# A change to a kernel

A Trainium2 kernel in Tile for eight cores. Each change is traced through the code before it is run; then its result is given, and at the end why.

## The inputs

From the reference program:

~~~python
kernel_name = 'mk_prb_d1_jaxref_r8_953e90'
~~~

The reference program's inputs, by name, type and shape, before any split over the cores:

~~~text
L0_attn_x: bfloat16 [8, 512, 128]
L0_attn_Wq: bfloat16 [128, 128]
L0_attn_bq: bfloat16 [128]
L0_attn_Wk: bfloat16 [128, 128]
L0_attn_bk: bfloat16 [128]
L0_attn_Wv: bfloat16 [128, 128]
L0_attn_bv: bfloat16 [128]
L0_attn_Wpos: bfloat16 [128, 128]
L0_attn_Wf: bfloat16 [128, 128]
L0_attn_bf: bfloat16 [128]
L0_attn_u: bfloat16 [16, 8]
L0_attn_v: bfloat16 [16, 8]
L0_attn_gamma: bfloat16 [128]
L0_attn_beta: bfloat16 [128]
L0_ffn_W13: bfloat16 [8, 128, 688]
L0_ffn_W2: bfloat16 [8, 344, 128]
L0_ffn_Wr: bfloat16 [128, 8]
~~~

## The kernel

This version passes the check below.

~~~python
import math
import ml_dtypes
import numpy as np
from concourse import bass, mybir
BF = mybir.dt.bfloat16
F32 = mybir.dt.float32
A = mybir.AluOpType
AF = mybir.ActivationFunctionType
AX = mybir.AxisListType
S, D, H, HD, E, F = 512, 128, 16, 8, 8, 344
EPS = 1e-5
SCALE = 1.0 / math.sqrt(128.0)
LO, HI = 1e-26, 1e26
N1 = 2
def input_shard_spec():
    return {"L0_attn_x": (("core_a", "core_b", "hbm"), None, None)}
def _tables():
    w = 1.0 / 10000.0 ** (np.arange(0.0, D, 2.0) / D)
    w2 = np.concatenate([w, w])[:, None]
    m = np.arange(S)[None, :]
    c_tab = np.cos((S - 1 - m) * w2)
    s_tab = np.sin((S - 1 - m) * w2)
    def pe(pos):
        return np.concatenate([np.sin(pos * w[:, None]), np.cos(pos * w[:, None])], 0)
    sel = np.zeros((128, 4, 144))
    for s in range(4):
        for b in range(4):
            h = 4 * b + s
            for c in range(8):
                sel[32 * b + c, s, 8 * h + c] = 1
            sel[32 * b + 8, s, 128 + h] = 1
    keep = np.ones((128, 64))
    keep[127, 48:] = 0
    p = np.arange(128)[:, None]
    c = np.arange(128)[None, :]
    mask_u = (p >= c).astype(np.float32)
    slot = np.concatenate([((p // 8) % 4 == s) for s in range(4)] + [(p // 8 == h) for h in range(16)], 1)
    iota = np.tile(np.arange(8.0), (128, 4))
    parts = dict(
        ident=np.eye(128), slot=slot, iota=iota,
        c0=c_tab[:, :256], s0=s_tab[:, :256], c1=c_tab[:, 256:], s1=s_tab[:, 256:],
        pl=pe(m), pu=pe(m - S), mu=mask_u, keep=keep, sel=sel.reshape(128, -1),
    )
    off, at = {}, 0
    for k, v in parts.items():
        off[k] = (at, at + v.shape[1])
        at += v.shape[1]
    return np.concatenate(list(parts.values()), 1).astype(ml_dtypes.bfloat16), off
def kernel(tc, ins, outs):
    nc = tc.nc
    out = outs[0]
    g = {k.replace("L0_", "").replace("attn_", "").replace("ffn_", ""): v for k, v in ins.items()}
    consts, off = _tables()
    cd = nc.inline_tensor(consts, name="k_consts")
    early = off["c0"][0]
    with tc.sbuf_pool(name="sb", bufs=1) as sb, tc.sbuf_pool(name="wk", bufs=3) as wk, tc.sbuf_pool(
        name="ep", bufs=8
    ) as ep, tc.psum_pool(name="ps", bufs=1) as ps:
        def bank(tag, dt=F32, n=512):
            return ps.tile([128, n], dt, tag=tag, bufs=6 if tag == "sc" else 1, name=tag)
        dmy = sb.tile([128, 2], F32, name="dmy")
        nc.vector.memset(dmy[:], 1.0)
        nc.scalar.activation(out=dmy[:, 1:2], in_=dmy[:, 0:1], func=AF.Sqrt)
        rows = sb.tile([8, 128], BF, name="rows")
        nc.vector.memset(rows[:], 0.0)
        rows2 = sb.tile([2, 128], BF, name="rows2")
        ones = sb.tile([128, 512], BF, name="ones")
        nc.vector.memset(ones[:], 1.0)
        x = sb.tile([128, 4, 128], BF, name="x")
        nc.sync.dma_start(out=x[:], in_=g["x"][0, :, :].rearrange("(p t) d -> p t d", t=4))
        ct = sb.tile([128, consts.shape[1]], BF, name="ct")
        nc.scalar.dma_start(out=ct[:, 0:early], in_=cd[:, 0:early])
        wr = sb.tile([128, 8], BF, name="wr")
        wqkv = sb.tile([128, 3, 128], BF, name="wqkv")
        w13 = sb.tile([128, E, 2 * F], BF, name="w13")
        wpos = sb.tile([128, 128], BF, name="wpos")
        wpv = g["Wpos"].rearrange("(w two) c -> two w c", two=2)
        w2 = sb.tile([128, E, 3, 128], BF, name="w2")
        wf = sb.tile([128, 128], BF, name="wf")
        def row(t, i, n, eng):
            src = g[n]
            src = src[:, :].flatten() if len(src.shape) == 2 else src[:]
            eng.dma_start(out=t[i : i + 1, :], in_=src.rearrange("(a b) -> a b", a=1))
        nc.scalar.dma_start(out=wqkv[:, 0, :], in_=g["Wq"][:, :])
        for i, n in enumerate(("bq", "u", "v", "gamma", "beta")):
            row(rows, i, n, nc.sync)
        nc.scalar.dma_start(out=wr[:], in_=g["Wr"][:, :])
        nc.sync.dma_start(out=wpos[0:64, :], in_=wpv[0, :, :])
        nc.sync.dma_start(out=wpos[64:128, :], in_=wpv[1, :, :])
        nc.sync.dma_start(out=ct[:, early : off["pl"][0]], in_=cd[:, early : off["pl"][0]])
        nc.sync.dma_start(out=w13[:, 0:1, :], in_=g["W13"][0:1, :, :].rearrange("e p f -> p e f"))
        nc.sync.dma_start(out=wqkv[:, 1, :], in_=g["Wk"][:, :])
        nc.sync.dma_start(out=wqkv[:, 2, :], in_=g["Wv"][:, :])
        nc.sync.dma_start(out=w13[:, 1:N1, :], in_=g["W13"][1:N1, :, :].rearrange("e p f -> p e f"))
        for e0, e1 in ((0, N1), (N1, E)):
            for k in range(3):
                n = 128 if k < 2 else 88
                nc.sync.dma_start(
                    out=w2[0:n, e0:e1, k, :],
                    in_=g["W2"][e0:e1, 128 * k : 128 * k + n, :].rearrange("e p d -> p e d"),
                )
            if e0 == 0:
                nc.sync.dma_start(out=ct[:, off["pl"][0] :], in_=cd[:, off["pl"][0] :])
                for i, n in enumerate(("bv", "bf")):
                    row(rows2, i, n, nc.sync)
                nc.sync.dma_start(out=wf[:], in_=g["Wf"][:, :])
        nc.sync.dma_start(out=w13[:, N1:E, :], in_=g["W13"][N1:E, :, :].rearrange("e p f -> p e f"))
        def c_(k):
            return ct[:, off[k][0] : off[k][1]]
        ident = c_("ident")
        slot0 = off["slot"][0]
        pl, pu = c_("pl"), c_("pu")
        muu = c_("mu").bitcast(mybir.dt.uint16)
        va_ = sb.tile([128, 4, 16, 32], BF, name="vaug")
        nc.gpsimd.memset(va_[:], 0.0)
        nc.gpsimd.memset(va_[:, :, :, 8:9], 1.0)
        rp = sb.tile([128, 16, 513], BF, name="rp")
        nc.gpsimd.memset(rp[:, :, 512:513], 0.0)
        zT = sb.tile([128, 513], BF, name="zT")
        nc.gpsimd.memset(zT[:, 512:513], 0.0)
        st = sb.tile([128, 4, 6], F32, name="st")
        mv = sb.tile([128, 4, 2], F32, name="mv")
        for t in range(4):
            nc.vector.bn_stats(st[:, t, :], x[:, t, :])
        for t in range(4):
            nc.vector.bn_aggr(mv[:, t, :], st[:, t, :])
        va = sb.tile([128, 2, 4], F32, name="va")
        nc.vector.tensor_scalar(out=va[:, 0, :], in0=mv[:, :, 1], scalar1=EPS, scalar2=None, op0=A.add)
        nc.vector.tensor_scalar(
            out=va[:, 1, :], in0=mv[:, :, 1], scalar1=1.0 + EPS, scalar2=EPS * EPS, op0=A.mult, op1=A.add
        )
        rstd = sb.tile([128, 2, 4], F32, name="rstd")
        nc.scalar.activation(out=va[:], in_=va[:], func=AF.Sqrt)
        nc.scalar.activation(out=dmy[:, 1:2], in_=va[:, 0, 0:1], func=AF.Silu)
        nc.vector.reciprocal(rstd[:], va[:])
        xn = sb.tile([128, 4, 128], BF, name="xn")
        z = sb.tile([128, 4, 128], BF, name="z")
        for dst, i in ((z, 1), (xn, 0)):
            for t in range(4):
                nc.vector.tensor_scalar(
                    out=dst[:, t, :], in0=x[:, t, :], scalar1=mv[:, t, 0:1], scalar2=rstd[:, i, t : t + 1],
                    op0=A.subtract, op1=A.mult,
                )
        xT = sb.tile([128, 512], BF, name="xT")
        xnT = sb.tile([128, 512], BF, name="xnT")
        def transposed(src, tag):
            p = ps.tile([128, 512], BF, tag=tag, bufs=6 if tag == "sc" else 1, name="tp")
            for t in range(4):
                nc.tensor.transpose(p[:, 128 * t : 128 * t + 128], src[:, t, :], ident)
            return p
        lg = bank("ud")
        def p_logits():
            for t in range(4):
                nc.tensor.matmul(
                    lg[:, 8 * t : 8 * t + 8], lhsT=xT[:, 128 * t : 128 * t + 128], rhs=wr[:], start=True, stop=True
                )
            nc.tensor.matmul(lg[:, 32:40], lhsT=ones[:, 0:128], rhs=wr[:], start=True, stop=True)
        col = sb.tile([128, 8], F32, name="col")
        col2 = sb.tile([128, 2], F32, name="col2")
        betac = sb.tile([128, 1], BF, name="betac")
        wg = sb.tile([128, 3, 128], BF, name="wg")
        bias = sb.tile([128, 2], F32, name="bias")
        tmpb = sb.tile([128, 1], F32, name="tmpb")
        bvt = sb.tile([128, 1], BF, name="bvt")
        dg = sb.tile([128, 3, 128], BF, name="dg")
        wpt = sb.tile([128, 256], BF, name="wpt")
        wps = sb.tile([128, 16, 256], BF, name="wps")
        zb = sb.tile([128, 1], F32, name="zb")
        zb16 = sb.tile([128, 1], BF, name="zb16")
        kb16 = sb.tile([128, 1], BF, name="kb16")
        kb = sb.tile([128, 1], F32, name="kb")
        qu = sb.tile([128, 512], BF, name="qu")
        qv = sb.tile([128, 512], BF, name="qv")
        kmat = sb.tile([128, 512], BF, name="kmat")
        km = sb.tile([128, 4, 512], BF, name="km")
        qss = sb.tile([128, 512], F32, name="qss")
        sdg = sb.tile([128, 64], F32, name="sdg")
        vss = sb.tile([128, 512], BF, name="vss")
        z4 = zT[:, 0:512].rearrange("k (p t) -> k t p", t=4)
        z41 = zT[:, 1:513].rearrange("k (p t) -> k t p", t=4)
        def p_z():
            nc.scalar.activation(
                out=z4, in_=transposed(z, "sc")[:].rearrange("k (t p) -> k t p", t=4), func=AF.Identity, accum_out=zb[:]
            )
            nc.vector.tensor_scalar(out=zb16[:], in0=zb[:], scalar1=-1.0 / S, scalar2=None, op0=A.mult)
        def p_cols():
            cp = ps.tile([128, 8], BF, tag="sc", bufs=6, name="cp")
            nc.tensor.transpose(cp[:], rows[:], ident[0:8, 0:8])
            nc.vector.tensor_copy(out=col[:], in_=cp[:])
            nc.vector.tensor_copy(out=betac[:], in_=col[:, 4:5])
            nc.vector.tensor_scalar(out=wg[:, 0, :], in0=wqkv[:, 0, :], scalar1=col[:, 3:4], scalar2=None, op0=A.mult)
            bp = bank("sc")
            nc.tensor.matmul(bp[:, 0:1], lhsT=wqkv[:, 0, :], rhs=betac[:], start=True, stop=True)
            nc.vector.tensor_tensor(out=tmpb[:], in0=bp[:, 0:1], in1=col[:, 0:1], op=A.add)
            nc.vector.tensor_scalar(out=bias[:, 0:2], in0=col[:, 1:3], scalar1=tmpb[:], scalar2=None, op0=A.add)
        def p_cols2():
            cp = ps.tile([128, 2], BF, tag="sc", bufs=6, name="cp2")
            nc.tensor.transpose(cp[:], rows2[:], ident[0:2, 0:2])
            nc.vector.tensor_copy(out=col2[:], in_=cp[:])
            bp = bank("sc")
            nc.tensor.matmul(bp[:, 1:2], lhsT=wqkv[:, 2, :], rhs=betac[:], start=True, stop=True)
            nc.vector.tensor_tensor(out=bvt[:], in0=bp[:, 1:2], in1=col2[:, 0:1], op=A.add)
            nc.vector.tensor_scalar(out=dg[:, 1, :], in0=ident, scalar1=col2[:, 1:2], scalar2=None, op0=A.mult)
        def p_wpos():
            wp = ps.tile([128, 128], BF, tag="sc", bufs=6, name="wp")
            nc.tensor.transpose(wp[:], wpos[:], ident)
            nc.vector.tensor_copy(out=wpt[:, 0:128], in_=wp[:])
            nc.vector.tensor_scalar(out=wpt[:, 128:192], in0=wp[:, 64:128], scalar1=-1.0, scalar2=None, op0=A.mult)
            nc.vector.tensor_copy(out=wpt[:, 192:256], in_=wp[:, 0:64])
        def p_wps(h):
            nc.gpsimd.tensor_scalar(
                out=wps[:, h, :], in0=wpt[:], scalar1=ct[:, slot0 + 4 + h : slot0 + 5 + h], scalar2=0.0,
                op0=A.mult, op1=A.add,
            )
        def p_q():
            pr = bank("sc")
            nc.tensor.matmul(pr[:], lhsT=wg[:, 0, :], rhs=zT[:, 0:512], start=True, stop=True)
            nc.scalar.activation(out=qv[:], in_=pr[:], func=AF.Identity, bias=bias[:, 1:2])
            nc.scalar.activation(out=qu[:], in_=pr[:], func=AF.Identity, bias=bias[:, 0:1])
        def p_kb():
            nc.vector.tensor_scalar(out=wg[:, 1:3, :], in0=wqkv[:, 1:3, :], scalar1=col[:, 3:4], scalar2=None, op0=A.mult)
            kp = bank("ud")
            nc.tensor.matmul(kp[:, 0:1], lhsT=wg[:, 1, :], rhs=zb16[:], start=True, stop=True)
            nc.vector.tensor_copy(out=kb16[:], in_=kp[:, 0:1])
            nc.vector.tensor_copy(out=kb[:], in_=kb16[:])
        def p_k():
            pr = bank("sc")
            nc.tensor.matmul(pr[:], lhsT=wg[:, 1, :], rhs=zT[:, 0:512], start=True, stop=True)
            nc.scalar.activation(out=kmat[:], in_=pr[:], func=AF.Identity, bias=kb[:])
        def p_km(s):
            nc.gpsimd.tensor_scalar(
                out=km[:, s, :], in0=kmat[:], scalar1=ct[:, slot0 + s : slot0 + s + 1], scalar2=0.0,
                op0=A.mult, op1=A.add,
            )
        def p_v():
            vp = bank("sc")
            for t in range(4):
                nc.tensor.matmul(
                    vp[:, 128 * t : 128 * t + 128], lhsT=zT[:, 128 * t : 128 * t + 128], rhs=wg[:, 2, :],
                    start=True, stop=True,
                )
            nc.scalar.copy(va_[:, :, :, 0:8], vp[:].rearrange("p (t h d) -> p t h d", t=4, d=8))
        def p_sq():
            nc.vector.tensor_scalar(out=dg[:, 0, :], in0=ident, scalar1=bias[:, 0:1], scalar2=None, op0=A.mult)
            nc.vector.tensor_scalar(out=dg[:, 2, :], in0=ident, scalar1=kb[:], scalar2=None, op0=A.mult)
            qs = bank("rv")
            for t in range(4):
                o = qs[:, 128 * t : 128 * t + 128]
                nc.tensor.matmul(o, lhsT=z4[:, t, :], rhs=wg[:, 0, :], start=True, stop=False)
                nc.tensor.matmul(o, lhsT=ones[:, 0:128], rhs=dg[:, 0, :], start=False, stop=True)
            nc.vector.tensor_copy(out=qss[:], in_=qs[:])
        def p_sk():
            ks = bank("rv")
            for t in range(4):
                nc.tensor.matmul(
                    ks[:, 128 * t : 128 * t + 128], lhsT=z41[:, t, :], rhs=wg[:, 1, :], start=True, stop=False
                )
                nc.tensor.matmul(
                    ks[:, 128 * t : 128 * t + 128], lhsT=ones[:, 0:128], rhs=dg[:, 2, :], start=False, stop=True
                )
            nc.vector.tensor_tensor(out=qss[:], in0=ks[:], in1=qss[:], op=A.mult)
            nc.vector.tensor_reduce(
                out=sdg[:], in_=qss[:].rearrange("p (h d) -> p h d", d=8), axis=AX.X, op=A.add
            )
        def p_sv():
            vs = bank("sc")
            for t in range(4):
                nc.tensor.matmul(
                    vs[:, 128 * t : 128 * t + 128], lhsT=z41[:, t, :], rhs=wg[:, 2, :], start=True, stop=True
                )
            nc.vector.tensor_copy(out=vss[:], in_=vs[:])
        def rotate(h, eng):
            tt = wk.tile([128, 2, 2, 256], BF, name="tt")
            for i in range(2):
                r = bank("sc")
                for k in range(2):
                    nc.tensor.matmul(
                        r[:, 256 * k : 256 * k + 256],
                        lhsT=wps[:, h, 128 * k : 128 * k + 128],
                        rhs=qv[:, 256 * i : 256 * i + 256],
                        start=True,
                        stop=True,
                    )
                nc.vector.tensor_tensor(
                    out=tt[:, i].rearrange("p k c -> p (k c)"),
                    in0=r[:],
                    in1=ct[:, off["c0"][0] + 512 * i : off["c0"][0] + 512 * i + 512],
                    op=A.mult,
                )
            eng.tensor_tensor(
                out=rp[:, h, 0:512].rearrange("p (i c) -> p i c", i=2), in0=tt[:, :, 0, :], in1=tt[:, :, 1, :], op=A.add
            )
        xcs = {}
        def scaled(e, tag):
            cb = ps.tile([128, 2, 512], BF, tag=tag, bufs=6 if tag == "sc" else 1, name="cb")
            for k in range(2):
                for t in range(4):
                    nc.tensor.transpose(
                        cb[:, k, 128 * t : 128 * t + 128], cw[:, t, e + k : e + k + 1].to_broadcast([128, 128]), ident
                    )
            xc = sb.tile([128, 2, 512], BF, name=f"xc{e}")
            nc.vector.tensor_tensor(
                out=xc[:], in0=cb[:],
                in1=xnT[:].rearrange("p (a c) -> p a c", a=1).to_broadcast([128, 2, 512]), op=A.mult,
            )
            xcs[e], xcs[e + 1] = xc[:, 0, :], xc[:, 1, :]
        def hidden1(e, f, t0, nt):
            n = 128 if f < 2 else 88
            c0, c1 = 128 * t0, 128 * (t0 + nt)
            h1 = bank("sc")
            nc.tensor.matmul(
                h1[0:n, 0 : c1 - c0], lhsT=w13[:, e, 128 * f : 128 * f + n], rhs=xnT[:, c0:c1], start=True, stop=True
            )
            sl = wk.tile([128, 512], BF, name="sl", bufs=4)
            nc.scalar.activation(out=sl[0:n, 0 : c1 - c0], in_=h1[0:n, 0 : c1 - c0], func=AF.Silu)
            return sl
        def hidden3(e, f, t0, nt, sl, copy=False):
            n = 128 if f < 2 else 88
            c0, c1 = 128 * t0, 128 * (t0 + nt)
            cn = c1 - c0
            h3 = bank("sc")
            nc.tensor.matmul(
                h3[0:n, 0:cn], lhsT=w13[:, e, F + 128 * f : F + 128 * f + n], rhs=xcs[e][:, c0:c1],
                start=True, stop=True,
            )
            hh = wk.tile([128, 512], BF, name="hh", bufs=4)
            if copy:
                h3s = wk.tile([128, 512], BF, name="h3s")
                nc.scalar.copy(h3s[0:n, 0:cn], h3[0:n, 0:cn])
                h3 = h3s
            nc.vector.tensor_tensor(out=hh[0:n, 0:cn], in0=h3[0:n, 0:cn], in1=sl[0:n, 0:cn], op=A.mult)
            return hh
        def ffn(e0, e1, y, between, middle={}, depth=2, halves=0, start=0, upto=None, hs=None):
            todo = [(e, f, 0, 4) for e in range(e0, e1 - halves) for f in range(3)]
            for t0 in (0, 2) if halves else ():
                todo += [(e, f, t0, 2) for e in range(e1 - halves, e1) for f in range(3)]
            put = []
            for i, (e, f, t0, nt) in enumerate(todo):
                put += [(i, t) for t in range(t0, t0 + nt)]
            def where(t):
                return (y[t // 2], t % 2) if halves else (y, t)
            ends = {}
            for i, t in put:
                k = t // 2 if halves else 0
                ends.setdefault(k, [(i, t), None])[1] = (i, t)
            hs = {} if hs is None else hs
            for i in range(start, len(todo) + depth if upto is None else upto):
                if i < len(todo):
                    sl = hidden1(*todo[i])
                    for fn in middle.get(i, ()):
                        fn()
                    hs[i] = hidden3(*todo[i], sl, copy=i > 3 and i % 3 == 2 and todo[i][3] == 4)
                j = i - depth
                if j >= 0:
                    e, f, t0, nt = todo[j]
                    n = 128 if f < 2 else 88
                    hh = hs.pop(j)
                    for t in range(t0, t0 + nt):
                        yb_, k = where(t)
                        first, last = ends[t // 2 if halves else 0]
                        nc.tensor.matmul(
                            yb_[:, 128 * k : 128 * k + 128],
                            lhsT=hh[0:n, 128 * (t - t0) : 128 * (t - t0) + 128],
                            rhs=w2[0:n, e, f, :],
                            start=(j, t) == first,
                            stop=(j, t) == last,
                            skip_group_check=True,
                        )
                for fn in between.get(i, ()):
                    fn()
            return hs
        cw = sb.tile([128, 4, 8], BF, name="cw")
        def p_route():
            swr = sb.tile([128, 8], F32, name="swr")
            nc.vector.tensor_copy(out=swr[:], in_=lg[:, 32:40])
            ms = sb.tile([128, 4, 8], F32, name="ms")
            nc.vector.tensor_tensor(
                out=ms[:],
                in0=mv[:, :, 0:1].to_broadcast([128, 4, 8]),
                in1=swr[:].rearrange("p (a e) -> p a e", a=1).to_broadcast([128, 4, 8]),
                op=A.mult,
            )
            lc = sb.tile([128, 4, 8], F32, name="lc")
            nc.vector.tensor_tensor(
                out=lc[:], in0=lg[:, 0:32].rearrange("p (t e) -> p t e", t=4), in1=ms[:], op=A.subtract
            )
            mx = sb.tile([128, 4, 8], F32, name="mx")
            mi = sb.tile([128, 4, 8], mybir.dt.uint32, name="mi")
            for t in range(4):
                nc.vector.max(mx[:, t, :], lc[:, t, :])
            for t in range(4):
                nc.vector.max_index(mi[:, t, :], mx[:, t, :], lc[:, t, :])
            dl = sb.tile([128, 4], F32, name="dl")
            nc.vector.tensor_tensor(out=dl[:], in0=mx[:, :, 0], in1=mx[:, :, 1], op=A.subtract)
            nc.vector.tensor_tensor(out=dl[:], in0=dl[:], in1=rstd[:, 0, :], op=A.mult)
            th = sb.tile([128, 4], F32, name="th")
            nc.scalar.activation(out=th[:], in_=dl[:], func=AF.Tanh, scale=0.5)
            mif = sb.tile([128, 4, 2], F32, name="mif")
            nc.vector.tensor_copy(out=mif[:], in_=mi[:, :, 0:2])
            cwp = sb.tile([128, 2, 4, 8], F32, name="cwp")
            for k in range(2):
                nc.vector.tensor_tensor(
                    out=cwp[:, k],
                    in0=c_("iota").rearrange("p (t e) -> p t e", t=4),
                    in1=mif[:, :, k : k + 1].to_broadcast([128, 4, 8]),
                    op=A.is_equal,
                )
            w12 = sb.tile([128, 4, 2], F32, name="w12")
            nc.vector.tensor_scalar(out=w12[:, :, 0], in0=th[:], scalar1=0.5, scalar2=0.5, op0=A.mult, op1=A.add)
            nc.vector.tensor_scalar(out=w12[:, :, 1], in0=th[:], scalar1=-0.5, scalar2=0.5, op0=A.mult, op1=A.add)
            for k in range(2):
                nc.vector.tensor_tensor(
                    out=cwp[:, k], in0=cwp[:, k], in1=w12[:, :, k : k + 1].to_broadcast([128, 4, 8]), op=A.mult
                )
            nc.vector.tensor_tensor(out=cw[:], in0=cwp[:, 0], in1=cwp[:, 1], op=A.add)
        def rot_half(h, i, tt, tag):
            r = bank(tag)
            for k in range(2):
                nc.tensor.matmul(
                    r[:, 256 * k : 256 * k + 256],
                    lhsT=wps[:, h, 128 * k : 128 * k + 128],
                    rhs=qv[:, 256 * i : 256 * i + 256],
                    start=True,
                    stop=True,
                )
            nc.vector.tensor_tensor(
                out=tt[:, i].rearrange("p k c -> p (k c)"),
                in0=r[:],
                in1=ct[:, off["c0"][0] + 512 * i : off["c0"][0] + 512 * i + 512],
                op=A.mult,
            )
        avs, es = [], {}
        def values(s):
            av = bank("rv")
            for J in range(4):
                for B in range(4):
                    nc.tensor.matmul(
                        av[32 * B : 32 * B + 32, :],
                        lhsT=va_[:, J, 4 * B + s, :],
                        rhs=es[4 * s + J][:, B, :],
                        start=J == 0,
                        stop=J == 3,
                        tile_position=(0, 32 * B),
                        skip_group_check=True,
                    )
            a = sb.tile([128, 512], BF, name=f"avs{s}")
            (nc.scalar.copy if s == 3 else nc.vector.tensor_copy)(a[:], av[:])
            avs.append(a)
        def quad(n, fills):
            s, J = divmod(n, 4)
            scs = []
            ud = bank("ud")
            ee = ep.tile([128, 4, 512], BF, name="ee")
            es[n] = ee
            c0 = max(0, 128 * J - 1)
            c1 = 128 * J + 127
            lo = 1 if J == 0 else 0
            ks = slice(128 * J, 128 * J + 128)
            tt = wk.tile([128, 2, 2, 256], BF, name="tt") if s < 3 else None
            hr = 4 * J + s + 1
            place = {} if s == 3 else {-1: 0, 3: 1}
            if s in (1, 2) and J == 1:
                place = {0: 0, 3: 1}
            if -1 in place:
                rot_half(hr, 0, tt, "sc" if n == 0 else "rv")
            for B in range(4):
                nc.tensor.matmul(
                    ud[:, 128 * B + lo : 128 * B + 128], lhsT=pu[:, ks],
                    rhs=rp[:, 4 * B + s, 128 * J + lo : 128 * J + 128],
                    start=True, stop=True, skip_group_check=True,
                )
            for B in range(4):
                h = 4 * B + s
                sc = bank("sc")
                scs.append(sc)
                if J:
                    nc.tensor.matmul(
                        sc[:, 0:c0], lhsT=pu[:, ks], rhs=rp[:, h, 1 : 128 * J],
                        start=True, stop=False, skip_group_check=True,
                    )
                nc.tensor.matmul(
                    sc[:, c0:512], lhsT=pl[:, ks], rhs=rp[:, h, c0:512],
                    start=J == 0, stop=False, skip_group_check=True,
                )
                nc.vector.copy_predicated(sc[:, c0:c1], muu[:, lo:128], ud[:, 128 * B + lo : 128 * B + 128])
                if B in fills:
                    fills[B]()
                if B in place:
                    rot_half(hr, place[B], tt, "sc" if place[B] else "rv")
            if s < 3:
                (nc.vector if J == 3 else nc.gpsimd).tensor_tensor(
                    out=rp[:, hr, 0:512].rearrange("p (i c) -> p i c", i=2),
                    in0=tt[:, :, 0, :], in1=tt[:, :, 1, :], op=A.add,
                )
            if s and J == 0:
                values(s - 1)
            for B in range(4):
                nc.tensor.matmul(
                    scs[B][:],
                    lhsT=km[32 * B : 32 * B + 32, s, ks],
                    rhs=qu[32 * B : 32 * B + 32, :],
                    start=False,
                    stop=True,
                    tile_position=(32 * B, 0),
                    skip_group_check=True,
                )
            for B in range(4):
                nc.scalar.activation(out=ee[:, B, :], in_=scs[B][:], func=AF.Exp, scale=SCALE)
            for b in range(0, 4, 4 if n < 15 else 2):
                b1 = b + 4 if n < 15 else b + 2
                nc.gpsimd.affine_select(
                    out=ee[:, b:b1, c0:c1], in_=ee[:, b:b1, c0:c1], pattern=[[0, b1 - b], [-1, 128 - lo]],
                    compare_op=A.not_equal, fill=0.0, base=-lo, channel_multiplier=1,
                )
        w = sb.tile([128, 4, 16], BF, name="w")
        wv = sb.tile([128, 4, 144], BF, name="wv")
        def p_w():
            nc.scalar.activation(out=w[:].rearrange("p t h -> p (t h)"), in_=sdg[:], func=AF.Exp, scale=SCALE)
            nc.vector.tensor_tensor(
                out=wv[:, :, 128:144], in0=w[:], in1=c_("keep").rearrange("p (t h) -> p t h", t=4), op=A.mult
            )
            nc.vector.tensor_tensor(
                out=wv[:, :, 0:128].rearrange("p t (h d) -> p t h d", d=8),
                in0=vss[:].rearrange("p (t h d) -> p t h d", t=4, d=8),
                in1=wv[:, :, 128:144].rearrange("p t (h a) -> p t h a", a=1).to_broadcast([128, 4, 16, 8]),
                op=A.mult,
            )
        at = sb.tile([128, 4, 128], BF, name="at")
        aT = sb.tile([128, 512], BF, name="aT")
        ok = sb.tile([128, 4, 16], BF, name="ok")
        cnt = sb.tile([1, 1], F32, name="cnt")
        flag = sb.tile([1, 1], mybir.dt.int32, name="flag")
        yb = sb.tile([128, 512], F32, name="yb")
        mines = [sb.tile([128, 256], BF, name=f"mine{i}") for i in range(2)]
        everys = [sb.tile([128, 8, 256], BF, name=f"every{i}") for i in range(2)]
        def p_tk(i):
            tk = bank("rv")
            for k in range(2):
                t = 2 * i + k
                o = tk[:, 144 * k : 144 * k + 144]
                nc.tensor.matmul(o, lhsT=ident, rhs=wv[:, t, :], start=True, stop=False)
                for s in range(4):
                    nc.tensor.matmul(
                        o,
                        lhsT=avs[s][:].rearrange("k (p t) -> k t p", t=4)[:, t, :],
                        rhs=ct[:, off["sel"][0] + 144 * s : off["sel"][0] + 144 * s + 144],
                        start=False,
                        stop=s == 3,
                    )
            tkv = tk[:, 0:288].rearrange("p (t c) -> p t c", t=2)
            sums = tkv[:, :, 128:144]
            low = sb.tile([128, 2, 16], F32, name=f"low{i}")
            nc.vector.tensor_scalar(out=low[:], in0=sums, scalar1=LO, scalar2=None, op0=A.is_ge)
            nc.vector.scalar_tensor_tensor(
                out=ok[:, 2 * i : 2 * i + 2, :], in0=sums, scalar=HI, in1=low[:], op0=A.is_le, op1=A.mult
            )
            rc = sb.tile([128, 2, 16], F32, name=f"rc{i}")
            nc.vector.reciprocal(rc[:], tkv[:, :, 128:144])
            nc.vector.tensor_tensor(
                out=at[:, 2 * i : 2 * i + 2, :].rearrange("p t (h d) -> p t h d", d=8),
                in0=tkv[:, :, 0:128].rearrange("p t (h d) -> p t h d", d=8),
                in1=rc[:].rearrange("p t (h a) -> p t h a", a=1).to_broadcast([128, 2, 16, 8]),
                op=A.mult,
            )
        def p_flag():
            fp = bank("rv")
            nc.tensor.matmul(
                fp[0:1, 0:64], lhsT=ones[:, 0:1], rhs=ok[:].rearrange("p t h -> p (t h)"), start=True, stop=True
            )
            nc.vector.tensor_reduce(out=cnt[:], in_=fp[0:1, 0:64], axis=AX.X, op=A.min)
            nc.vector.tensor_scalar(out=flag[:], in0=cnt[:], scalar1=127.5, scalar2=None, op0=A.is_lt)
        def p_aT():
            nc.scalar.copy(aT[:], transposed(at, "rv")[:])
        def p_out():
            fo = bank("rv")
            for t in range(4):
                o = fo[:, 128 * t : 128 * t + 128]
                nc.tensor.matmul(o, lhsT=aT[:, 128 * t : 128 * t + 128], rhs=wf[:], start=True, stop=True)
            nc.vector.tensor_tensor(out=yb[:], in0=fo[:], in1=ya[:], op=A.add)
        def exact():
            with tc.For_i(0, 16, 1) as h:
                qm = wk.tile([128, 512], BF, name="qm", bufs=1)
                nc.vector.tensor_scalar(
                    out=qm[:], in0=qu[:], scalar1=ct[:, bass.ds(h + (slot0 + 4), 1)], scalar2=None, op0=A.mult
                )
                rh = wk.tile([128, 513], BF, name="rh", bufs=1)
                nc.vector.tensor_copy(out=rh[:], in_=rp[:, bass.ds(h, 1), :].rearrange("p a c -> p (a c)"))
                vh = wk.tile([128, 4, 8], BF, name="vh", bufs=1)
                nc.vector.tensor_copy(
                    out=vh[:], in_=va_[:, :, bass.ds(h, 1), 0:8].rearrange("p t a d -> p t (a d)")
                )
                oh = wk.tile([128, 4, 8], BF, name="oh", bufs=1)
                q4 = qm[:].rearrange("k (p t) -> k t p", t=4)
                l4 = rh[:, 0:512].rearrange("k (p t) -> k t p", t=4)
                u4 = rh[:, 1:513].rearrange("k (p t) -> k t p", t=4)
                for t in range(4):
                    best = None
                    for lhsT, rhs, op, base, sign in (
                        (l4, pl, A.is_ge, t, 1),
                        (u4, pu, A.is_ge, t + 2, -1),
                        (None, None, A.is_equal, t + 1, 1),
                    ):
                        sp = bank("rv")
                        nc.tensor.matmul(sp[:], lhsT=q4[:, t, :], rhs=kmat[:], start=True, stop=lhsT is None)
                        if lhsT is not None:
                            nc.tensor.matmul(sp[:], lhsT=lhsT[:, t, :], rhs=rhs, start=False, stop=True)
                        sx = wk.tile([128, 512], F32, name="sx", bufs=1)
                        nc.vector.tensor_copy(out=sx[:], in_=sp[:])
                        sm = wk.tile([128, 512], F32, name="sm", bufs=2)
                        nc.gpsimd.affine_select(
                            out=sm[:], in_=sx[:], pattern=[[-sign, 512]], compare_op=op, fill=-3.0e38,
                            base=sign * base, channel_multiplier=4 * sign,
                        )
                        if best is not None:
                            nc.vector.tensor_tensor(out=sm[:], in0=sm[:], in1=best[:], op=A.max)
                        best = sm
                    top = wk.tile([128, 1], F32, name="top", bufs=1)
                    nc.vector.tensor_reduce(out=top[:], in_=best[:], axis=AX.X, op=A.max)
                    nc.vector.tensor_scalar(
                        out=best[:], in0=best[:], scalar1=top[:], scalar2=None, op0=A.subtract
                    )
                    eb = wk.tile([128, 512], BF, name="eb", bufs=1)
                    den = wk.tile([128, 1], F32, name="den", bufs=1)
                    nc.scalar.activation(out=eb[:], in_=best[:], func=AF.Exp, scale=SCALE, accum_out=den[:])
                    nc.vector.reciprocal(den[:], den[:])
                    ebv = eb[:].rearrange("p (t c) -> p t c", t=4)
                    ebT = wk.tile([128, 512], BF, name="ebT", bufs=1)
                    nc.vector.tensor_copy(out=ebT[:], in_=transposed(ebv, "rv")[:])
                    vo = bank("rv")
                    for J in range(4):
                        nc.tensor.matmul(
                            vo[:, 0:8], lhsT=ebT[:, 128 * J : 128 * J + 128], rhs=vh[:, J, :],
                            start=J == 0, stop=J == 3,
                        )
                    nc.vector.tensor_scalar(
                        out=oh[:, t, :], in0=vo[:, 0:8], scalar1=den[:], scalar2=None, op0=A.mult
                    )
                nc.vector.tensor_copy(out=at[:, :, bass.ds(h * 8, 8)], in_=oh[:])
            p_aT()
            p_out()
            nc.scalar.activation(out=dmy[:, 1:2], in_=dmy[:, 0:1], func=AF.Silu)
        with tc.manual_schedule(engines={mybir.EngineType.PE, mybir.EngineType.Pool}):
            wu = bank("rv")
            for i in range(7):
                nc.tensor.matmul(wu[:], lhsT=ones[:, 0:128], rhs=ones[:], start=True, stop=True)
            nc.scalar.copy(xT[:], transposed(x, "sc")[:])
            p_z()
            nc.vector.tensor_copy(out=xnT[:], in_=transposed(xn, "sc")[:])
            p_cols()
            p_wpos()
            p_wps(0)
            p_logits()
            p_q()
            p_kb()
            p_route()
            rotate(0, nc.vector)
            for h in (4, 8, 12):
                p_wps(h)
            first = [(e, f) for e in range(N1) for f in range(3)]
            sls, hhs = {}, {}
            def g1(i):
                sls[i] = hidden1(*first[i], 0, 4)
            def g3(i):
                hhs[i] = hidden3(*first[i], 0, 4, sls.pop(i), copy=True)
            def gy(i):
                e, f = first[i]
                n = 128 if f < 2 else 88
                hh = hhs.pop(i)
                for t in range(4):
                    nc.tensor.matmul(
                        yp[:, 128 * t : 128 * t + 128], lhsT=hh[0:n, 128 * t : 128 * t + 128], rhs=w2[0:n, e, f, :],
                        start=i == 0 and t == 0, stop=False, skip_group_check=True,
                    )
            g1(0)
            p_k()
            g1(1)
            rotate(4, nc.gpsimd)
            g1(2)
            p_km(0)
            p_wps(1)
            p_wps(5)
            scaled(0, "rv")
            yp = bank("rv")
            g3(0)
            rotate(8, nc.gpsimd)
            g3(1)
            g3(2)
            gy(0)
            g1(3)
            g3(3)
            rotate(12, nc.vector)
            gy(1)
            g1(4)
            g3(4)
            gy(2)
            p_v()
            g1(5)
            nc.scalar.activation(out=dmy[0:88, 1:2], in_=sls[5][0:88, 0:1], func=AF.Exp)
            g3(5)
            gy(3)
            p_cols2()
            ya = sb.tile([128, 512], F32, name="ya")
            def p_ya():
                for t in range(4):
                    o = yp[:, 128 * t : 128 * t + 128]
                    for lhsT, rhs in (
                        (ident, x[:, t, :]),
                        (ones[:, 0:128], dg[:, 1, :]),
                        (bvt[:].to_broadcast([128, 128]), wf[:]),
                    ):
                        nc.tensor.matmul(
                            o, lhsT=lhsT, rhs=rhs, start=False, stop=False, skip_group_check=True
                        )
                nc.scalar.copy(ya[:], yp[:])
            fills = {
                0: {0: lambda: gy(4), 1: lambda: gy(5), 2: p_ya},
                12: {},
                13: {3: p_sq},
                14: {3: p_sk},
                15: {3: lambda: scaled(N1, "rv")},
            }
            for n in range(16):
                if n < 10:
                    p_wps(4 * ((n + 2) % 4) + (n + 2) // 4 + 1)
                if n in (1, 5, 9):
                    p_km(n // 4 + 1)
                quad(n, fills.get(n, {}))
            ys = [bank("ud"), bank("sc")]
            carry = ffn(
                N1, E, ys,
                {
                    0: [p_sv],
                    1: [lambda: scaled(N1 + 2, "rv"), p_w],
                    4: [lambda: p_tk(0)],
                    6: [lambda: p_tk(1), lambda: scaled(N1 + 4, "sc")],
                    8: [p_flag],
                    9: [p_aT],
                    11: [p_out],
                },
                middle={2: [lambda: values(3)]},
                halves=2,
                upto=3 * (E - N1 - 2) + 1,
            )
        bad = nc.values_load(flag[0:1, 0:1], min_val=0, max_val=1)
        with tc.If(bad == 1, preferred_fallthrough_block=False):
            exact()
        with tc.manual_schedule(engines={mybir.EngineType.PE}):
            ffn(N1, E, ys, {}, halves=2, start=3 * (E - N1 - 2) + 1, hs=carry)
        with tc.collective(
            replica_groups=[list(range(8))], shared_outs=[e[:] for e in everys], sems=2
        ) as cc:
            for i in range(2):
                nc.vector.tensor_tensor(
                    out=mines[i][:], in0=ys[i][:, 0:256], in1=yb[:, 256 * i : 256 * i + 256], op=A.add
                )
                cc.remote_dma_broadcast_einops(
                    everys[i][:], mines[i][:], remote_sem=cc.sems[i], repeat="R p f -> S p R f"
                )
            for i in range(2):
                cc.wait_inc(cc.sems[i], 16, acquire=[everys[i][:]])
                for k in range(2):
                    (nc.sync if k else nc.scalar).dma_start(
                        out=out[4 * k : 4 * k + 4, :, :].rearrange("r (p t) d -> p r t d", t=4)[:, :, 2 * i : 2 * i + 2, :],
                        in_=everys[i][:, 4 * k : 4 * k + 4, :].rearrange("p r (t d) -> p r t d", t=2),
                    )
~~~

## The check

Each version is built for the chip and then run in the instruction-level simulator with its race detector on. The run must end, and the outputs must be finite and agree with the reference within bounds. A version can fail by a data race, a semaphore race, a deadlock, NaN or inf, wrong values, a read of memory that it has not written, or a refusal by the build. The simulator fills memory that was never written with NaN and refuses most reads of bytes that still belong to an earlier tile. Tile gives a tile its slot at its first write; tiles of one tag take their slots in the order in which the code first writes them, while other ready work may be reordered; a deadlock over slots is found when the kernel is built.

## Change 1, to the kernel above

~~~diff
--- before.py
+++ after.py
@@ -57,7 +57,7 @@
         name="ep", bufs=8
     ) as ep, tc.psum_pool(name="ps", bufs=1) as ps:
         def bank(tag, dt=F32, n=512):
-            return ps.tile([128, n], dt, tag=tag, bufs=6 if tag == "sc" else 1, name=tag)
+            return ps.tile([128, n], dt, tag=tag, bufs=7 if tag == "sc" else 1, name=tag)
         dmy = sb.tile([128, 2], F32, name="dmy")
         nc.vector.memset(dmy[:], 1.0)
         nc.scalar.activation(out=dmy[:, 1:2], in_=dmy[:, 0:1], func=AF.Sqrt)
@@ -144,7 +144,7 @@
         xT = sb.tile([128, 512], BF, name="xT")
         xnT = sb.tile([128, 512], BF, name="xnT")
         def transposed(src, tag):
-            p = ps.tile([128, 512], BF, tag=tag, bufs=6 if tag == "sc" else 1, name="tp")
+            p = ps.tile([128, 512], BF, tag=tag, bufs=7 if tag == "sc" else 1, name="tp")
             for t in range(4):
                 nc.tensor.transpose(p[:, 128 * t : 128 * t + 128], src[:, t, :], ident)
             return p
@@ -184,7 +184,7 @@
             )
             nc.vector.tensor_scalar(out=zb16[:], in0=zb[:], scalar1=-1.0 / S, scalar2=None, op0=A.mult)
         def p_cols():
-            cp = ps.tile([128, 8], BF, tag="sc", bufs=6, name="cp")
+            cp = ps.tile([128, 8], BF, tag="sc", bufs=7, name="cp")
             nc.tensor.transpose(cp[:], rows[:], ident[0:8, 0:8])
             nc.vector.tensor_copy(out=col[:], in_=cp[:])
             nc.vector.tensor_copy(out=betac[:], in_=col[:, 4:5])
@@ -194,7 +194,7 @@
             nc.vector.tensor_tensor(out=tmpb[:], in0=bp[:, 0:1], in1=col[:, 0:1], op=A.add)
             nc.vector.tensor_scalar(out=bias[:, 0:2], in0=col[:, 1:3], scalar1=tmpb[:], scalar2=None, op0=A.add)
         def p_cols2():
-            cp = ps.tile([128, 2], BF, tag="sc", bufs=6, name="cp2")
+            cp = ps.tile([128, 2], BF, tag="sc", bufs=7, name="cp2")
             nc.tensor.transpose(cp[:], rows2[:], ident[0:2, 0:2])
             nc.vector.tensor_copy(out=col2[:], in_=cp[:])
             bp = bank("sc")
@@ -202,7 +202,7 @@
             nc.vector.tensor_tensor(out=bvt[:], in0=bp[:, 1:2], in1=col2[:, 0:1], op=A.add)
             nc.vector.tensor_scalar(out=dg[:, 1, :], in0=ident, scalar1=col2[:, 1:2], scalar2=None, op0=A.mult)
         def p_wpos():
-            wp = ps.tile([128, 128], BF, tag="sc", bufs=6, name="wp")
+            wp = ps.tile([128, 128], BF, tag="sc", bufs=7, name="wp")
             nc.tensor.transpose(wp[:], wpos[:], ident)
             nc.vector.tensor_copy(out=wpt[:, 0:128], in_=wp[:])
             nc.vector.tensor_scalar(out=wpt[:, 128:192], in0=wp[:, 64:128], scalar1=-1.0, scalar2=None, op0=A.mult)
@@ -243,14 +243,14 @@
         def p_sq():
             nc.vector.tensor_scalar(out=dg[:, 0, :], in0=ident, scalar1=bias[:, 0:1], scalar2=None, op0=A.mult)
             nc.vector.tensor_scalar(out=dg[:, 2, :], in0=ident, scalar1=kb[:], scalar2=None, op0=A.mult)
-            qs = bank("rv")
+            qs = bank("sc")
             for t in range(4):
                 o = qs[:, 128 * t : 128 * t + 128]
                 nc.tensor.matmul(o, lhsT=z4[:, t, :], rhs=wg[:, 0, :], start=True, stop=False)
                 nc.tensor.matmul(o, lhsT=ones[:, 0:128], rhs=dg[:, 0, :], start=False, stop=True)
             nc.vector.tensor_copy(out=qss[:], in_=qs[:])
         def p_sk():
-            ks = bank("rv")
+            ks = bank("sc")
             for t in range(4):
                 nc.tensor.matmul(
                     ks[:, 128 * t : 128 * t + 128], lhsT=z41[:, t, :], rhs=wg[:, 1, :], start=True, stop=False
@@ -292,7 +292,7 @@
             )
         xcs = {}
         def scaled(e, tag):
-            cb = ps.tile([128, 2, 512], BF, tag=tag, bufs=6 if tag == "sc" else 1, name="cb")
+            cb = ps.tile([128, 2, 512], BF, tag=tag, bufs=7 if tag == "sc" else 1, name="cb")
             for k in range(2):
                 for t in range(4):
                     nc.tensor.transpose(
@@ -431,7 +431,7 @@
             )
         avs, es = [], {}
         def values(s):
-            av = bank("rv")
+            av = bank("sc")
             for J in range(4):
                 for B in range(4):
                     nc.tensor.matmul(
@@ -462,7 +462,7 @@
             if s in (1, 2) and J == 1:
                 place = {0: 0, 3: 1}
             if -1 in place:
-                rot_half(hr, 0, tt, "sc" if n == 0 else "rv")
+                rot_half(hr, 0, tt, "sc" if n == 0 else "sc")
             for B in range(4):
                 nc.tensor.matmul(
                     ud[:, 128 * B + lo : 128 * B + 128], lhsT=pu[:, ks],
@@ -486,7 +486,7 @@
                 if B in fills:
                     fills[B]()
                 if B in place:
-                    rot_half(hr, place[B], tt, "sc" if place[B] else "rv")
+                    rot_half(hr, place[B], tt, "sc" if place[B] else "sc")
             if s < 3:
                 (nc.vector if J == 3 else nc.gpsimd).tensor_tensor(
                     out=rp[:, hr, 0:512].rearrange("p (i c) -> p i c", i=2),
@@ -534,7 +534,7 @@
         mines = [sb.tile([128, 256], BF, name=f"mine{i}") for i in range(2)]
         everys = [sb.tile([128, 8, 256], BF, name=f"every{i}") for i in range(2)]
         def p_tk(i):
-            tk = bank("rv")
+            tk = bank("sc")
             for k in range(2):
                 t = 2 * i + k
                 o = tk[:, 144 * k : 144 * k + 144]
@@ -563,16 +563,16 @@
                 op=A.mult,
             )
         def p_flag():
-            fp = bank("rv")
+            fp = bank("sc")
             nc.tensor.matmul(
                 fp[0:1, 0:64], lhsT=ones[:, 0:1], rhs=ok[:].rearrange("p t h -> p (t h)"), start=True, stop=True
             )
             nc.vector.tensor_reduce(out=cnt[:], in_=fp[0:1, 0:64], axis=AX.X, op=A.min)
             nc.vector.tensor_scalar(out=flag[:], in0=cnt[:], scalar1=127.5, scalar2=None, op0=A.is_lt)
         def p_aT():
-            nc.scalar.copy(aT[:], transposed(at, "rv")[:])
+            nc.scalar.copy(aT[:], transposed(at, "sc")[:])
         def p_out():
-            fo = bank("rv")
+            fo = bank("sc")
             for t in range(4):
                 o = fo[:, 128 * t : 128 * t + 128]
                 nc.tensor.matmul(o, lhsT=aT[:, 128 * t : 128 * t + 128], rhs=wf[:], start=True, stop=True)
@@ -600,7 +600,7 @@
                         (u4, pu, A.is_ge, t + 2, -1),
                         (None, None, A.is_equal, t + 1, 1),
                     ):
-                        sp = bank("rv")
+                        sp = bank("sc")
                         nc.tensor.matmul(sp[:], lhsT=q4[:, t, :], rhs=kmat[:], start=True, stop=lhsT is None)
                         if lhsT is not None:
                             nc.tensor.matmul(sp[:], lhsT=lhsT[:, t, :], rhs=rhs, start=False, stop=True)
@@ -625,8 +625,8 @@
                     nc.vector.reciprocal(den[:], den[:])
                     ebv = eb[:].rearrange("p (t c) -> p t c", t=4)
                     ebT = wk.tile([128, 512], BF, name="ebT", bufs=1)
-                    nc.vector.tensor_copy(out=ebT[:], in_=transposed(ebv, "rv")[:])
-                    vo = bank("rv")
+                    nc.vector.tensor_copy(out=ebT[:], in_=transposed(ebv, "sc")[:])
+                    vo = bank("sc")
                     for J in range(4):
                         nc.tensor.matmul(
                             vo[:, 0:8], lhsT=ebT[:, 128 * J : 128 * J + 128], rhs=vh[:, J, :],
@@ -640,7 +640,7 @@
             p_out()
             nc.scalar.activation(out=dmy[:, 1:2], in_=dmy[:, 0:1], func=AF.Silu)
         with tc.manual_schedule(engines={mybir.EngineType.PE, mybir.EngineType.Pool}):
-            wu = bank("rv")
+            wu = bank("sc")
             for i in range(7):
                 nc.tensor.matmul(wu[:], lhsT=ones[:, 0:128], rhs=ones[:], start=True, stop=True)
             nc.scalar.copy(xT[:], transposed(x, "sc")[:])
@@ -679,8 +679,8 @@
             p_km(0)
             p_wps(1)
             p_wps(5)
-            scaled(0, "rv")
-            yp = bank("rv")
+            scaled(0, "sc")
+            yp = bank("sc")
             g3(0)
             rotate(8, nc.gpsimd)
             g3(1)
@@ -717,7 +717,7 @@
                 12: {},
                 13: {3: p_sq},
                 14: {3: p_sk},
-                15: {3: lambda: scaled(N1, "rv")},
+                15: {3: lambda: scaled(N1, "sc")},
             }
             for n in range(16):
                 if n < 10:
@@ -730,7 +730,7 @@
                 N1, E, ys,
                 {
                     0: [p_sv],
-                    1: [lambda: scaled(N1 + 2, "rv"), p_w],
+                    1: [lambda: scaled(N1 + 2, "sc"), p_w],
                     4: [lambda: p_tk(0)],
                     6: [lambda: p_tk(1), lambda: scaled(N1 + 4, "sc")],
                     8: [p_flag],
~~~

### Trace

1. The diff, in order.
- `bank` and `transposed`: tag `sc` goes from 6 to 7 buffers.
- `p_cols`, `p_cols2`, `p_wpos`: their direct `ps.tile(... tag="sc", bufs=6)` become 7.
- `p_sq`, `p_sk`: `qs`, `ks` move from `rv` to `sc`.
- `scaled`: 7 buffers for `sc`.
- `values`: `av` moves to `sc`.
- `quad`: both `rot_half` calls always use `sc`.
- `p_tk`, `p_flag`, `p_aT`, `p_out`: `sc`.
- `exact`: `sp`, the transposed tile and `vo` move to `sc`.
- Main body: `wu`, `scaled(0)`, `yp` move to `sc`; so do `scaled(N1)` in the fills and `scaled(N1 + 2)` in the tail.
No SBUF tile, shape, index or explicit semaphore changes.

2. Space. Before: `sc` 6 + `rv` 1 + `ud` 1 = 8 banks. After: does any `rv` user survive? The printed users were `qs`, `ks`, `av`, two `rot_half` tags, `tk`, `fp`, `transposed(at)`, `fo`, `sp`, `transposed(ebv)`, `vo`, `wu`, `scaled(0)`, `yp`, `scaled(N1)` and `scaled(N1 + 2)`. Every one is in the diff. So 7 + 1 = 8 banks of 2 KiB, the 16 KiB per partition that the Trainium skill gives for PSUM. The widest tiles are `[128, 512]` F32 and `[128, 2, 512]` BF, 2048 bytes each, one bank. Every `sc` tile now states 7, so no count is mixed.

3. `yp` is the longest new occupant. It is first written at `gy(0)` and last read by `nc.scalar.copy(ya[:], yp[:])` in fill 2 of quad 0. Between them come `g1(3)`, `g3(3)`, two tiles of `rotate(12)`, `g1(4)`, `g3(4)`, `p_v`, `g1(5)`, `g3(5)`, two of `p_cols2`, one `rot_half` and three score tiles: 15 tiles over 7 slots. Would a strict ring come round to `yp`'s slot and block PE before `p_ya`? The passing kernel already has `ys = [bank("ud"), bank("sc")]`, where `ys[1]` lives through dozens of `h1`/`h3` tiles with 6 slots. A strict ring would have blocked there. Slots come from a free pool, so `yp` costs one slot and six stay usable.

4. The early body in PE order. `wu` is written by seven matmuls and read by nobody, so it is freed after the last of them. The transposes of `x`, `z`, `xn`, then `cp`, `bp`, `wp`, `pr` and the rotation tiles are each emptied by an ACT or DVE instruction that needs nothing later on PE. `h1` needs an `sl` slot to be emptied: `g1(0)`, `g1(1)`, `g1(2)` hold three of four before `g3(0)`. Then `scaled(0, "sc")` is emptied by the multiply with `xnT`; its input `cw` comes from `p_route`, whose PSUM input `lg` is in `ud`. Each `h3` is copied to `h3s`, freeing its bank. `hh` has four buffers: 0, 1, 2 are made, `gy(0)` consumes one, and so on. Nothing here ties up more than `yp` plus a tile or two.

5. Quad 0. `rot_half(1, 0)` takes a slot and is freed by its DVE multiply. Then come `sc0`, `gy(4)`, `sc1`, `gy(5)`, `sc2`, `p_ya`, `sc3` and the second `rot_half`. At the fullest point PE has `yp` + three scores that cannot leave until the `km` matmuls, and after `p_ya` four scores plus a rotation: 5 of 7. The `copy_predicated` on each score needs `ud` only, written already.

6. Quad 4 (s=1, J=0), a middle trip. Four scores are pinned; rotations for `{-1: 0, 3: 1}` free themselves on DVE. `values(0)` runs before the `km` matmuls, so `av` needs a fifth slot. The older quad's scores leave by Exp, whose `km` matmuls precede on PE. Does an Exp wait for an `ee` slot that `values` must release? `ep` has 8: quads 0 to 7 fill them; quad 8 reuses quad 0's, released by `values(0)` in quad 4; quads 12 to 15 reuse 4 to 7, released by `values(1)` in quad 8. No cycle: pinned maximum is 4 + `av` = 5, with two slots over.

7. Quads 13, 14, 15. `p_sq`, `p_sk` and `scaled(N1, "sc")` fire at B=3 with four pinned scores, making five. `qs` is emptied by `tensor_copy` to `qss`; `ks` by the multiply with `qss`; `cb` by its multiply. Each reader's other input is already produced.

8. The tail. `ys[1]` is first written at i=2, j=0, after `values(3)` in `middle`. It then pins one `sc` slot of seven. `tk`, `fp`, the `at` transpose and `fo` come one by one, each freed by DVE or ACT. `values(3)` sits between `hidden1` and `hidden3`; its bank is emptied by a scalar copy while `h1` is emptied by Silu. The carried loop stops at i=12, leaving only `hh` tiles in `hs`, untouched by the change.

9. `exact()`. Inside the If, `ys[1]` keeps one slot and six remain. `sp` is emptied into `sx`, the transposed tile into `ebT`, `vo` into `oh`, all within the same trip. A multi-slot tag inside that loop already exists as `sm` with `bufs=2`. `fo` at the end is read into `yb`.

10. Accumulation bits. Could a `start=True` in one tile clear another's bits? The Trainium skill's PSUM page limits the clear to one bank and the written quadrants, and two live tiles never share a bank. `yp` has one `start=True` at `i == 0 and t == 0`, then only `start=False`, so its other columns overwrite clear bits and later accumulate, as intended. The two column groups of `tk` finish one before the next starts. `av` uses four column tiles in separate quadrants.

11. Collisions. The `km` matmuls at `tile_position=(32 * B, 0)` are different row tiles; the Trainium skill warns that different row tiles into one bank collide. Each writes its own `scs[B]`, four live tiles, so four banks. A later tile in such a bank is written only after the Exp that read it, which follows that matmul's completion.

12. Unwritten reads. A bank handed from an earlier tile to `fp` or `bp` holds stale columns, but `fp[0:1, 0:64]`, `bp[:, 0:1]`, `bp[:, 1:2]` and `tk[:, 0:288]` are read only where written. `qs`, `ks`, `av`, `fo` are written over all 512 columns.

13. Weighing. The riskiest new access is `yp` in the shared tag; free-pool allocation (shown by `ys[1]`) and its release in `p_ya`, with at most five slots pinned of seven, close it. Bank total is exactly eight. A pass is expected; the remaining doubt is slot handling in the loop of `exact`.

Verdict before the run: it passes the check (chance of passing: 86 in 100).

### Result

The version deadlocked.

~~~text
concourse.bass_interp.DeadlockException: Deadlock detected!
Tile sc_1479 (needed by I-1459, BassTileConditionalBlock from kernel.py::745) is waiting for a slot of tag 'sc' (without tag= or offset=, a tile's tag is its name) of pool 'ps' (bufs=7); only 1 of that tag's slots is held (by sc_1189), but this control-flow block can't start until as many are free as its body uses.
If the tiles on a line above must be live at the same time, raise bufs= for their tag or give some of them another tag.
Core 0, ins I-1688, InstMatmult from kernel.py::311 deadlocked waiting for instruction I-1679, InstMatmult from kernel.py::578 to start in instruction I-1688
Core 0, ins I-1690, InstActivation from kernel.py::315 deadlocked waiting for instruction I-1688, InstMatmult from kernel.py::311 to complete in instruction I-1690
Core 0, ins I-1690, InstActivation from kernel.py::315 deadlocked waiting for instruction I-1679, InstMatmult from kernel.py::578 to start in instruction I-1690
Core 0, ins I-1692, InstMatmult from kernel.py::322 deadlocked waiting for instruction I-1688, InstMatmult from kernel.py::311 to start in instruction I-1692
Core 0, ins I-1694, InstTensorTensor from kernel.py::331 deadlocked waiting for instruction I-1690, InstActivation from kernel.py::315 to complete in instruction I-1694
Core 0, ins I-1694, InstTensorTensor from kernel.py::331 deadlocked waiting for instruction I-1692, InstMatmult from kernel.py::322 to complete in instruction I-1694
Core 0, ins I-1694, InstTensorTensor from kernel.py::331 deadlocked waiting for instruction I-1688, InstMatmult from kernel.py::311 to start in instruction I-1694
Core 0, ins I-1695, InstMatmult from kernel.py::361 deadlocked waiting for instruction I-1692, InstMatmult from kernel.py::322 to start in instruction I-1695
Core 0, ins I-1696, InstMatmult from kernel.py::361 deadlocked waiting for instruction I-1695, InstMatmult from kernel.py::361 to start in instruction I-1696
[cut]
~~~

## Trying a fix

The message says that a control-flow block cannot start until as many `sc` slots are free as its body uses; `sc_1189` holds one of seven. The change moved `sp`, the transposed tiles, `vo` and `fo` of `exact()` to `sc`. One trip of its loop names 4 * (3 + 1 + 1) = 20 such tiles, so the body likely claims all seven slots. The held tile is likely `ys[1]`, `bank("sc")`: it is written before the If and read by `mines` after it, so it never leaves first, and the carried `ffn` matmuls queue behind. The cut lines are not needed. A repair must leave `sc` empty across the If. Only 256 columns of each `ys` tile are used, so both fit the single `ud` bank, which keeps the merged tag whole; one `start` must then serve both halves.

~~~diff
--- before.py
+++ after.py
@@ -340,8 +340,4 @@
             def where(t):
                 return (y[t // 2], t % 2) if halves else (y, t)
-            ends = {}
-            for i, t in put:
-                k = t // 2 if halves else 0
-                ends.setdefault(k, [(i, t), None])[1] = (i, t)
             hs = {} if hs is None else hs
             for i in range(start, len(todo) + depth if upto is None else upto):
@@ -358,11 +354,10 @@
                     for t in range(t0, t0 + nt):
                         yb_, k = where(t)
-                        first, last = ends[t // 2 if halves else 0]
                         nc.tensor.matmul(
                             yb_[:, 128 * k : 128 * k + 128],
                             lhsT=hh[0:n, 128 * (t - t0) : 128 * (t - t0) + 128],
                             rhs=w2[0:n, e, f, :],
-                            start=(j, t) == first,
-                            stop=(j, t) == last,
+                            start=(j, t) == put[0],
+                            stop=(j, t) == put[-1],
                             skip_group_check=True,
                         )
@@ -726,5 +721,6 @@
                     p_km(n // 4 + 1)
                 quad(n, fills.get(n, {}))
-            ys = [bank("ud"), bank("sc")]
+            yu = bank("ud")
+            ys = [yu[:, 0:256], yu[:, 256:512]]
             carry = ffn(
                 N1, E, ys,
~~~

No `sc` tile then lives across the If, so all seven slots can come free before it, and `ud` is unused inside. The total stays at eight banks. The new risk is the shared bank: a second `start=True` would clear the first half's written bits, so only `put[0]` starts, and the other three column blocks overwrite clear bits, as `yp` does. A further slot fault in the nested loop, hidden so far, is the main doubt. Chance of passing: 85 in 100.

The patched version passed the check.

The run confirms that keeping `sc` free across the If and running both halves as one accumulation group passes the check; it does not show how many slots the body claims, and the patched version was not run on a chip. The patch cures the fault for the check and keeps the merged tag. It gives up an overlap: `mines[0]` now reads the bank that the second half's matmuls still write, so Tile makes it wait for them. That the held tile is `ys[1]` was a guess, marked likely; the run agrees with it, since `ys[1]` is the tile that the patch takes out of `sc`. The try said that a repair must leave `sc` empty across the If, which is too strict: the tiles of `exact()` could instead use a tag that nothing holds across the If, as in the passing kernel, at the price of the merged tag.

## Why change 1 failed

The rule that decides the case here comes from the message, as it puts it for tag `sc`: this control-flow block can't start until as many of that tag's slots are free as its body uses. Seven less the held one is six, so the body must count as seven, which is inferred. In the passing kernel the body used only the one-slot tag `rv`, which no tile held across the If, so `ys[1]` could keep its `sc` slot there.

On a chip. The build stops while the instructions are being ordered, so no program exists and nothing reaches a chip.

The trace in hindsight. Step 9 went wrong. It wrote "Inside the If, `ys[1]` keeps one slot and six remain" and closed because each tile is emptied within the same trip. It assumed slots inside the body are taken one at a time from whatever is free, and never asked what the block needs in order to start. Its comparison with `sm` does not help: nothing printed holds a slot of `sm` across the If.

The conflict could be suspected from the printed code, since a conditional scheduled as one unit cannot lean on work that queues behind it to free a slot. The rule for entering the block is stated only by the message, which gives no figure for the body's demand.

Step 13 repeats the error: "at most five slots pinned of seven" counts the straight-line code and leaves out the block's demand. The bank total in step 2 and the 15 tiles in step 3 recount correctly. The patched version keeps that total.

To carry over. When a change moves tiles inside a Tile If onto a tag that also has a tile live across that If, compare the slots the body uses as a whole with those left free at its entry. Tiles that are freed promptly inside the body do not settle the question.
